# A change to a kernel

A Trainium2 kernel in raw Bass for eight cores. Each change is traced through the code before it is run; then its result is given, and at the end why.

## The inputs

From the reference program:

~~~python
kernel_name = 'mk_xattn_ffn_d1_seqx_r8_83caf0'
~~~

The reference program's inputs, by name, type and shape, before any split over the cores:

~~~text
x: float32 [32, 64, 512]
ctx_4096: float32 [32, 64, 512]
L0_xattn_Wq: float32 [512, 64]
L0_xattn_Wk: float32 [512, 64]
L0_xattn_Wv: float32 [512, 64]
L0_xattn_Wo: float32 [64, 512]
L0_xattn_bo: float32 [64]
L0_xattn_g: float32 [1, 64, 1]
L0_ffn_U_top: float32 [512, 64]
L0_ffn_S_top: float32 [64]
L0_ffn_Vh_top: float32 [64, 512]
L0_ffn_U_tail: float32 [512, 448]
L0_ffn_S_tail: float32 [448]
L0_ffn_Vh_tail: float32 [448, 512]
L0_ffn_U_tail_r: float32 [512, 4]
L0_ffn_S_tail_r: float32 [4]
L0_ffn_Vh_tail_r: float32 [4, 512]
L0_ffn_alpha: float32 [64]
L0_ffn_beta: float32 [64]
L0_ffn_D: float32 [4]
L0_ffn_R: float32 [4, 4]
L0_ffn_bias: float32 [512]
~~~

## The kernel

This version passes the check below. Parts that the changes do not touch are left out, as marked.

~~~python
from contextlib import ExitStack
import numpy as np
import concourse.bass as bass
from concourse import mybir
ALU = mybir.AluOpType
ACT = mybir.ActivationFunctionType
AX = mybir.AxisListType
F32 = mybir.dt.float32
F32R = mybir.dt.float32r
P = 128
CORES = 8
BATCH, C, N = 32 // CORES, 64, 512
HEADS, DH = 8, 64
HID = HEADS * DH
PAIRS = BATCH // 2
TILES = HID // P
CHUNKS = N // P
UNITS = BATCH * CHUNKS
R_TOP, R_INT = 64, 4
R_TILES = N // P
SCALE = float(DH) ** -0.5
LN_EPS = 1e-5
NORM_EPS = 1e-12
BANK = 512
R_GROUPS = (0, 32, 64)
R_ROWS = R_GROUPS[-1] + R_INT
COL_G, COL_BO, COL_S = 0, C, 2 * C
COL_ALPHA, COL_BETA, COLS = COL_S + R_TILES, COL_S + R_TILES + 1, COL_S + R_TILES + 2
R4_V, R4_U, R4_R, R4_S, R4_D = 0, N, 2 * N, 2 * N + R_ROWS, 2 * N + R_ROWS + 1
R4_COLS = R4_D + 1
def ordered(steps):
    names = [step.rstrip("0123456789") for step in steps.split()]
    return [(name, int(step[len(name):])) for name, step in zip(names, steps.split())]
TENSOR_ORDER = ordered("""
    warm_up0 k_logit0 warm_up1 k_turn0 k_logit1 k_turn1 q_logit0 vo_product0 k_turn2 q_shift0 k_logit2 q_shift1
    k_turn3 q_logit1 k_turn4 k_logit3 q_shift2 q_shift3 k_turn5 q_turn0 q_logit2 q_turn1 k_turn6 k_logit4 q_turn2
    k_turn7 q_logit3 q_turn3 m_product0 m_product1 q_turn4 k_turn8 k_logit5 q_logit4 k_turn9 m_product2 m_product3
    k_turn10 q_turn5 k_logit6 k_turn11 q_logit5 q_turn6 g_product0 k_turn12 q_turn7 k_logit7 k_turn13 o_all0 o_all1
    o_all2 o_all3 k_turn14 q_logit6 k_turn15 q_turn8 rank_left0 m_product4 m_product5 m_product6 m_product7 q_turn9
    o_turn0 q_logit7 q_turn10 g_product1 q_turn11 w_product0 w_product1 w_product2 w_product3 w_product4 w_product5
    w_product6 w_product7 w_product8 w_product9 w_product10 w_product11 x1_turn0 q_turn12 o_part1 q_turn13
    w_product12 o_turn1 q_turn14 w_product13 w_product14 w_product15 q_turn15 o_part2 o_part3 o_turn2 x1_turn1
    ffn_all0 o_turn3 ffn_all1 ffn_all2 ffn_all3 ffn_half0 x1_turn2 x1_turn3 ffn_half1 ffn_half2 ffn_half3 ffn_half4
    ffn_half5 ffn_half6 ffn_half7
""")
SCALAR_ORDER = ordered("""
    k_exponent0 k_exponent1 k_copy0 k_copy1 k_exponent2 k_exponent3 k_copy2 q_exponent0 q_exponent1 k_copy3
    k_exponent4 k_exponent5 vo_scale0 vo_scale1 k_copy4 q_exponent2 q_exponent3 k_copy5 q_copy0 k_exponent6
    k_exponent7 q_copy1 k_copy6 v_sum0 q_exponent4 q_copy2 k_copy7 k_exponent8 k_exponent9 q_copy3 v_centre0 v_sum1
    q_exponent5 q_exponent6 k_copy8 q_copy4 u_high0 k_copy9 k_exponent10 k_exponent11 q_exponent7 k_copy10 q_copy5
    m_copy0 u_high1 k_copy11 q_exponent8 k_exponent12 q_copy6 k_exponent13 k_copy12 q_copy7 rank_sum0 k_copy13
    q_exponent9 q_exponent10 k_exponent14 k_exponent15 v_centre1 v_high0 k_copy14 o_copy0 k_copy15 q_exponent11
    rank_right0 v_high1 q_copy8 v_sum2 v_sum3 v_centre2 v_centre3 q_copy9 m_copy1 v_high2 q_copy10 v_high3 u_high2
    u_high3 o_square0 q_exponent12 q_exponent13 w_high0 q_exponent14 q_copy11 q_copy12 w_high2 q_exponent15 o_copy1
    q_copy13 o_square1 x1_high0 q_copy14 q_copy15 w_high3 o_copy2 o_square2 o_copy3 o_square3 x1_high1 x1_high2
    x1_high3
""")
VECTOR_ORDER = ordered("""
    k_maximum0 k_maximum1 x_stats0 x_moments0 x_variance0 x_normal0 k_maximum2 k_maximum3 q_maximum0 q_maximum1
    q_total0 k_maximum4 k_maximum5 q_total1 q_inverse0 x_stats1 q_maximum2 q_maximum3 singular0 q_inverse1
    x_moments1 k_maximum6 k_maximum7 q_total2 q_total3 x_variance1 q_inverse2 q_inverse3 rank_scale0 q_maximum4
    q_maximum5 q_subtract4 q_subtract5 k_maximum8 k_maximum9 q_total4 k_inverse0 singular1 q_inverse4 q_maximum6
    q_maximum7 q_subtract6 q_subtract7 x_normal1 singular2 q_total5 offset0 q_total6 k_maximum10 q_inverse5
    k_maximum11 q_inverse6 q_maximum8 q_maximum9 q_subtract8 q_subtract9 q_total7 q_inverse7 k_maximum12 k_maximum13
    q_maximum10 gain0 q_maximum11 g_normal0 q_total8 q_inverse8 rank_scale1 q_subtract10 k_maximum14 k_maximum15
    q_total9 q_subtract11 rank_basis0 rank_basis1 rank_core0 q_inverse9 rank_core1 q_total10 q_maximum12 q_inverse10
    q_maximum13 rank_split0 q_subtract12 q_subtract13 q_total11 u_low0 rank_rest0 q_inverse11 rank_split1
    q_maximum14 u_low1 u_low2 u_low3 ssq_total0 q_total12 ssq_clamp0 w_low0 q_inverse12 o_gain0 k_inverse1
    q_maximum15 g_normal1 o_scale0 q_subtract14 q_subtract15 q_total13 q_total14 q_inverse13 w_high1 w_low1
    x1_stats0 q_inverse14 q_total15 w_low2 q_inverse15 ssq_total1 x1_bias0 x1_moments0 o_gain1 ssq_clamp1 residual1
    w_low3 x1_variance0 ssq_total2 ssq_clamp2 o_gain2 x1_stats1 ssq_total3 ssq_clamp3 o_gain3 x1_low1 residual2
    residual3 y_sum0 x1_stats2 x1_stats3 x1_low2 x1_low3 x1_moments1 x1_bias1 x1_variance1 x1_bias2 x1_bias3 y_sum1
    y_sum2
""")
POOL_ORDER = ordered("""
    x_rstd0 q_norm0 q_norm1 q_norm2 q_norm3 x_rstd1 q_norm4 q_norm5 q_norm6 q_norm7 g_bias0 q_norm8 v_low0 q_norm9
    q_norm10 v_low1 q_norm11 v_low2 v_low3 norm_pow0 q_norm12 residual0 g_bias1 q_norm13 q_norm14 q_norm15 x1_low0
    norm_pow1 x1_rstd0 norm_pow2 norm_pow3 x1_rstd1
""")
WARM_UPS = 8, 4
SHIFTED = 4
WHOLE_TURNS = 9
TAIL_PARTS = 4
def key_unit(k):
    return 2 * (k // (2 * TILES)) + k % 2, k % (2 * TILES) // 2
def query_unit(v):
    return 2 * (v // (2 * CHUNKS)) + v % 2, v % (2 * CHUNKS) // 2
def rows_of(b):
    return slice(b % 2 * C, (b % 2 + 1) * C)
def half(h):
    return slice(h * N // 2, (h + 1) * N // 2)
FIRST_C, FIRST_WK, FIRST_X, FIRST_WQ = range(4)
WK_PARTS = (slice(0, P), slice(P, HID))
def tail_part(n):
    return (0, 0, range(CHUNKS)) if n == 0 else (1, n - 1, (range(2), range(2, 3), range(3, 4))[n - 1])
def span(js):
    return slice(js[0] * P, (js[-1] + 1) * P)
def xattn_ffn(nc, first, second, vo_w, ctx_t, cols, r4, bias, v_t, u_t, x_t, out):
    es = ExitStack()
    with es:
        def sb(name, shape, dt=F32):
            return es.enter_context(nc.sbuf_tensor(name, shape, dt))
        def sem(name):
            return es.enter_context(nc.semaphore(name))
        def bank(name):
            return es.enter_context(nc.psum_tensor(name, [P, BANK], F32))
        ps_kl = [bank("ps_kl0"), bank("ps_kl1")]
        ps_kt = es.enter_context(nc.psum_tensor("ps_kt", [P, 2, BANK], F32))
        ps_q = [bank("ps_q0"), bank("ps_q1")]
        ps_qt = bank("ps_qt")
        ps_mo = bank("ps_mo")
        ident = sb("ident", [P, P])
        ident_r = sb("ident_r", [P, P], F32R)
        minus_half = sb("minus_half", [P, 2 * CHUNKS])
        scratch = sb("scratch", [P, 1])
        wk_sb = sb("wk_sb", [P, HID])
        wq_sb = sb("wq_sb", [P, HID])
        vo_sb = sb("vo_sb", [P, TILES, 2, C])
        VO = sb("VO", [P, HEADS, 2, C])
        cols_sb = sb("cols_sb", [P, COLS])
        s_tmp = sb("s_tmp", [R_TOP, 2])
        r4_sb = sb("r4_sb", [R_ROWS, R4_COLS])
        r4_tmp = sb("r4_tmp", [R_ROWS, 2])
        R_r = sb("R_r", [R_ROWS, R_ROWS], F32R)
        Bm_r = sb("Bm_r", [R_ROWS, N], F32R)
        rb_r = sb("rb_r", [R_ROWS, N], F32R)
        vr_r = sb("vr_r", [R_ROWS, N], F32R)
        bias_bc = sb("bias_bc", [P, N])
        g_row = sb("g_row", [P, C])
        bo_row = sb("bo_row", [P, C])
        v_sb = sb("v_sb", [P, R_TILES, N])
        u_sb = sb("u_sb", [P, R_TILES, N])
        v_mean = sb("v_mean", [P, R_TILES])
        vr_mean = sb("vr_mean", [R_ROWS, 1])
        V_hi = sb("V_hi", [P, R_TILES, N], F32R)
        V_lo = sb("V_lo", [P, R_TILES, N], F32R)
        U_hi = sb("U_hi", [P, R_TILES, N], F32R)
        U_lo = sb("U_lo", [P, R_TILES, N], F32R)
        c_in = sb("c_in", [P, PAIRS, N])
        x_nrm = sb("x_nrm", [P, PAIRS, N])
        ctxT = sb("ctxT", [P, BATCH, CHUNKS, C])
        x_pair = sb("x_pair", [P, PAIRS, N])
        xT = sb("xT", [P, PAIRS, N])
        st1 = sb("st1", [P, PAIRS, 6])
        mv1 = sb("mv1", [P, PAIRS, 2])
        var1 = sb("var1", [P, PAIRS])
        rstd1 = sb("rstd1", [P, PAIRS])
# ... lines 148 to 168 left out
        x1T_lo = [sb(f"x1T_lo{p}", [P, N], F32R) for p in range(PAIRS)]
        x1b = [sb(f"x1b{p}", [P, N]) for p in range(PAIRS)]
        st2 = sb("st2", [P, PAIRS, CHUNKS, 6])
        mv2 = sb("mv2", [P, PAIRS, 2])
# ... lines 173 to 175 left out
        with ExitStack() as early:
            ekT = [early.enter_context(nc.sbuf_tensor(f"ekT{b}", [P, CHUNKS, HID], F32)) for b in range(BATCH)]
# ... lines 178 to 185 left out
        vo_zero, vo_mm, vo_ok = sem("vo_zero"), sem("vo_mm"), sem("vo_ok")
        s_ok, g_row_ok, bo_row_ok, r4_ok = sem("s_ok"), sem("g_row_ok"), sem("bo_row_ok"), sem("r4_ok")
        rb_mm, rb_ok, vr_ok = sem("rb_mm"), sem("rb_ok"), sem("vr_ok")
        v_hi_ok, u_hi_ok, u_lo_ok = sem("v_hi_ok"), sem("u_hi_ok"), sem("u_lo_ok")
        v_mean_ok, v_cen_ok, vr_mean_ok = sem("v_mean_ok"), sem("v_cen_ok"), sem("vr_mean_ok")
        v_lo_ok = [sem(f"v_lo_ok{r}") for r in range(R_TILES)]
        core_ok, bm_ok, rank_ok, warm_ok = sem("core_ok"), sem("bm_ok"), sem("rank_ok"), sem("warm_ok")
        x_st, x_mv, x_var, x_rs = sem("x_st"), sem("x_mv"), sem("x_var"), sem("x_rs")
# ... lines 194 to 197 left out
        q_logits, q_max, q_shifted, q_exp = sem("q_logits"), sem("q_max"), sem("q_shifted"), sem("q_exp")
        q_sum, q_rec, q_norm, q_tr, q_less = sem("q_sum"), sem("q_rec"), sem("q_norm"), sem("q_tr"), sem("q_less")
        def sems(name):
            return [sem(f"{name}{p}") for p in range(PAIRS)]
# ... lines 202 to 215 left out
        def columns(n):
            return len(tail_part(n)[2]) * P
        def out_at(n):
            return slice(0, columns(n))
        def turned_at(n):
            return slice(0, N) if n == 0 else slice(N // 2, N // 2 + columns(n))
        def wait(eng, s, value):
            if value > 0:
                eng.wait_ge(s, value)
        def halves(p, h):
            return 2 if p == 0 else 2 * p + h + 1
        def channels(ap):
            return ap.rearrange("p (g c) -> p g c", c=C)
        def heads(ap):
            return ap.rearrange("p (h d) -> p h d", h=HEADS)
        block = es.enter_context(nc.Block())
        @block.sync
        def _(sp):
# ... lines 234 to 238 left out
            sp.dma_start(vo_sb[:], vo_w).then_inc(vo_in, 16)
            sp.dma_start(cols_sb[:], cols).then_inc(cols_in, 16)
            sp.dma_start(ctxT[:], ctx_t).then_inc(ctxT_in, 16)
            sp.dma_start(c_in[:, 1, :], second[:, 0, :]).then_inc(c_landed[1], 16)
            sp.dma_start(x_pair[:, 1, :], second[:, 1, :]).then_inc(x_landed[1], 16)
            sp.dma_start(r4_sb[:], r4).then_inc(r4_in, 16)
            sp.dma_start(v_sb[:], v_t).then_inc(v_in, 16)
            sp.dma_start(u_sb[:], u_t).then_inc(u_in, 16)
            sp.dma_start(bias_bc[:], bias.to_broadcast([P, N])).then_inc(bc_in, 16)
            sp.dma_start(xT[:], x_t).then_inc(xT_in, 16)
            sp.wait_ge(y_ok[0], 1)
            sp.dma_start(out[0], y[0][:]).then_inc(y_out, 16)
            for h in range(2):
                sp.wait_ge(y_ok[1], h + 1)
                sp.dma_start(out[1, :, half(h)], y[1][:, half(h)]).then_inc(y_out, 16)
            sp.wait_ge(y_out, 16 * 3)
        @block.gpsimd
        def _(pool):
            last = [(pool_const, 2)]
            def x_rstd(p):
                pool.wait_ge(x_var, p + 1)
                pool.tensor_tensor(rstd1[:, p:p + 1], var1[:, p:p + 1], minus_half[:, 0:1], ALU.pow).then_inc(x_rs, 1)
                last[0] = (x_rs, p + 1)
            def q_norm_(v):
                pool.wait_ge(q_rec, v + 1)
                wait(pool, q_tr, v - 1)
                pool.tensor_tensor(qn[v % 2][:], eq[v % 3][:], rec_q[:, v, :].unsqueeze(2).to_broadcast([P, HEADS, DH]),
                                   ALU.mult).then_inc(q_norm, 1)
                last[0] = (q_norm, v + 1)
            def v_low(r):
                pool.wait_ge(v_hi_ok, r + 1)
                pool.tensor_tensor(V_lo[:, r, :], v_sb[:, r, :], V_hi[:, r, :], ALU.subtract).then_inc(v_lo_ok[r], 1)
                last[0] = (v_lo_ok[r], 1)
            def norm_pow(n):
                p, at, js = tail_part(n)
                pool.wait_ge(ssq_ok[p], at + 1)
                chunks = slice(js[0], js[-1] + 1)
                pool.tensor_tensor(rnorm[:, p, chunks, :], ssq_c[:, p, chunks, :],
                                   minus_half[:, 0:2 * len(js)].rearrange("p (j b) -> p j b", b=2), ALU.pow).then_inc(rn_ok[p], 1)
                last[0] = (rn_ok[p], at + 1)
            def residual(_):
                pool.wait_ge(xT_in, 16)
                pool.wait_ge(os_ok, 1)
                pool.tensor_tensor(x1T[0][:], o_g[0][:], xT[:, 0, :], ALU.add).then_inc(x1_ok[0], 1)
                last[0] = (x1_ok[0], 1)
            def x1_low(_):
                pool.wait_ge(x1_hi_ok[0], 1)
                pool.tensor_tensor(x1T_lo[0][:], x1T[0][:], x1T_hi[0][:], ALU.subtract).then_inc(x1_lo_ok[0], 1)
                last[0] = (x1_lo_ok[0], 1)
            def g_bias(p):
                pool.wait_ge(bo_row_ok, 1)
                pool.wait_ge(gm_ok, p + 1)
                G = G_sb[:, p, :, :, :].rearrange("p t b o -> p (t b) o")
                pool.tensor_tensor(G, G, bo_row[:].unsqueeze(1).to_broadcast([P, 2 * TILES, C]), ALU.add).then_inc(g_sb, 1)
                last[0] = (g_sb, p + 1)
            def x1_rstd(p):
                pool.wait_ge(var_ok[p], 1)
                pool.tensor_tensor(rstd2[:, p:p + 1], var2[:, p:p + 1], minus_half[:, 0:1], ALU.pow).then_inc(rstd_ok[p], 1)
                last[0] = (rstd_ok[p], 1)
            pool.memset(ident[:], 0.0).then_inc(pool_const, 1)
            pool.memset(minus_half[:], -0.5).then_inc(pool_const, 1)
            pool.wait_ge(pool_const, 1)
            pool.affine_select(out=ident[:], in_=ident[:], compare_op=ALU.not_equal, fill=1.0, base=0,
                               pattern=[[-1, P]], channel_multiplier=1).then_inc(ident_ok, 1)
            pool.memset(VO[:], 0.0).then_inc(vo_zero, 1)
            steps = {"x_rstd": x_rstd, "q_norm": q_norm_, "v_low": v_low, "residual": residual, "norm_pow": norm_pow,
                     "g_bias": g_bias, "x1_low": x1_low, "x1_rstd": x1_rstd}
            for step, i in POOL_ORDER:
                steps[step](i)
        @block.tensor
        def _(pe):
            def k_logit(u):
                p, t = u // TILES, u % TILES
                at = slice(t * P, (t + 1) * P)
                wait(pe, k_exp, 2 * u)
                if u < 2:
                    pe.wait_ge(wk_in[u], 16)
                if t == 0:
                    pe.wait_ge(c_landed[p], 16)
                for b in range(2):
                    last = pe.matmul(ps_kl[b][:], wk_sb[rows_of(b), at], c_in[rows_of(b), p, :], start=True, stop=True)
                last.then_inc(k_logits, 2)
            def k_turn(k):
                if k == 0:
                    pe.wait_ge(ident_ok, 1)
                pe.wait_ge(k_exp, k + 1)
                wait(pe, k_sb, k)
                for j in range(CHUNKS):
                    for h in range(2):
                        r = slice(h * C, (h + 1) * C)
                        last = pe.transpose(ps_kt[:, h, j * C:(j + 1) * C], ek[k % 4][r, j * P:(j + 1) * P], ident[r, r])
                last.then_inc(k_tr, 1)
# ... lines 331 to 344 left out
            def g_product(p):
                pe.wait_ge(m_sb, p + 1)
                for t in range(TILES):
                    for h in range(2):
                        at = t * P + h * DH
                        last = pe.matmul(ps_mo[h * DH:(h + 1) * DH, t * P:(t + 1) * P], M_sb[:, at:at + DH],
                                         VO[:, 2 * t + h, :, :], start=True, stop=True)
                last.then_inc(g_mm, 1)
# ... lines 353 to 367 left out
            def q_shift(v):
                if v == 0:
                    pe.wait_ge(ident_ok, 2)
                pe.wait_ge(q_max, v + 1)
                pe.matmul(ps_q[v % 2][:], ident_r[:], neg_max_q[v % 2][:].unsqueeze(2).to_broadcast([P, HEADS, DH]),
                          start=False, stop=True, skip_group_check=True).then_inc(q_shifted, 1)
            def q_turn(v):
                pe.wait_ge(q_norm, v + 1)
                if v == 0:
                    pe.wait_ge(vo_ok, 4)
# ... lines 378 to 388 left out
            def o_product(p, t, bank_at, q_at):
                for b in range(2):
                    last = pe.matmul(bank_at[b * C:(b + 1) * C, :], G_sb[:, p, t, b, :], qT[2 * p + b][:, t, q_at],
                                     start=(t == 0), stop=(t == TILES - 1))
                return last
            def o_all(t):
                if t == 0:
                    wait(pe, q_sb, 2 * CHUNKS)
                    pe.wait_ge(g_sb, 1)
                last = o_product(0, t, o_bank[0], slice(0, N))
                if t == TILES - 1:
                    last.then_inc(o_mm[0], 1)
            def o_part(n):
                _, at, js = tail_part(n)
                wait(pe, q_sb, 2 * CHUNKS + 2 * (js[-1] + 1))
                if n == 1:
                    pe.wait_ge(g_sb, 2)
                elif n == 2:
                    pe.wait_ge(st_ok[0], 1)
                    pe.wait_ge(x1b_ok[0], 1)
                for t in range(TILES):
                    last = o_product(1, t, o_bank[n][:, out_at(n)], span(js))
                last.then_inc(o_mm[1], 1)
            def o_turn(n):
                p, at, js = tail_part(n)
                pe.wait_ge(o_ok[p], at + 1)
                if p == 0:
                    pe.wait_ge(q_sb, WHOLE_TURNS)
                ps = x1_bank[n][:, turned_at(n)]
                for i, j in enumerate(js):
                    last = pe.transpose(ps[:, i * P:(i + 1) * P], o_sb[p][:, j * P:(j + 1) * P], ident[:])
                last.then_inc(o_tr[p], 1)
            def x1_turn(n):
                p, at, js = tail_part(n)
                pe.wait_ge(x1_ok[p], at + 1)
                ps = x1_bank[n][:, out_at(n)]
                for i, j in enumerate(js):
                    last = pe.transpose(ps[:, i * P:(i + 1) * P], x1T[p][:, j * P:(j + 1) * P], ident[:])
                last.then_inc(x1_tr[p], 1)
            def w_product(n):
                i, r = n // R_TILES, n % R_TILES
                ps = w_bank[i % 2]
                if n == 0:
# ... lines 432 to 434 left out
                if i == 0:
                    pe.wait_ge(v_lo_ok[r], 1)
                    pe.wait_ge(u_lo_ok, r + 1)
                if r == 0 and i >= 2:
                    pe.wait_ge(w_lo_ok, i - 1)
                for a, b in ((V_hi, U_hi), (V_lo, U_hi), (V_hi, U_lo)):
                    pe.matmul(ps[:], a[:, r, i * P:(i + 1) * P], b[:, r, :], start=(r == 0 and a is V_hi and b is U_hi),
                              stop=False)
                if r == R_TILES - 1:
                    pe.matmul(ps[:], vr_r[:, i * P:(i + 1) * P], rb_r[:], start=False, stop=True).then_inc(w_mm, 1)
            def ffn_product(p, i, cols, bank_at):
                at = slice(i * P, (i + 1) * P)
                for a, b in ((x1T_hi, W_hi), (x1T_lo, W_hi), (x1T_hi, W_lo)):
                    last = pe.matmul(bank_at, a[p][:, at], b[:, i, cols], start=(i == 0 and a is x1T_hi and b is W_hi),
                                     stop=(i == CHUNKS - 1 and b is W_lo))
                return last
            def ffn_all(i):
                pe.wait_ge(x1_lo_ok[0], 1)
                pe.wait_ge(w_lo_ok, CHUNKS)
                last = ffn_product(0, i, slice(0, N), y_bank[:])
                if i == CHUNKS - 1:
                    last.then_inc(y_mm[0], 1)
            def ffn_half(n):
                i, h = n // 2, n % 2
                for q in range(1, TAIL_PARTS):
                    if tail_part(q)[2][0] == i:
                        pe.wait_ge(x1_lo_ok[1], q)
                pe.wait_ge(w_lo_ok, CHUNKS)
                if i == 0:
                    pe.wait_ge(*((q_exp, UNITS) if SHIFTED >= UNITS else (q_less, UNITS - SHIFTED)))
                last = ffn_product(1, i, half(h), y_half[h][:, half(h)])
                if i == CHUNKS - 1:
                    last.then_inc(y_mm[1], 1)
            def rank_left(_):
                pe.wait_ge(rank_ok, 2)
                pe.wait_ge(k_exp, UNITS - 1)
                pe.matmul(rb_bank[0:R_ROWS, :], R_r[:], Bm_r[:], start=True, stop=True).then_inc(rb_mm, 1)
            def vo_product(_):
                pe.wait_ge(vo_in, 16)
                for side, ps in ((0, ps_mo), (1, ps_qt)):
                    r = slice(side * DH, (side + 1) * DH)
                    for t in range(TILES):
                        for b in range(2):
                            last = pe.matmul(ps[b * C:(b + 1) * C, t * C:(t + 1) * C], vo_sb[r, t, 0, :], vo_sb[r, t, 1, :],
                                             start=True, stop=True)
                    last.then_inc(vo_mm, 1)
            def warm_up(n):
                pe.wait_ge(warm_ok, 1)
                for i in range(WARM_UPS[n]):
                    pe.matmul(ps_kt[:, 0, :], U_hi[:, 0, 0:P], U_hi[:, 0, :], start=True, stop=True)
            steps = {"k_logit": k_logit, "k_turn": k_turn, "m_product": m_product, "g_product": g_product,
                     "q_logit": q_logit, "q_shift": q_shift, "q_turn": q_turn, "o_all": o_all, "o_part": o_part,
                     "o_turn": o_turn, "x1_turn": x1_turn, "w_product": w_product,
                     "ffn_all": ffn_all, "ffn_half": ffn_half, "rank_left": rank_left,
                     "vo_product": vo_product, "warm_up": warm_up}
            for step, i in TENSOR_ORDER:
                steps[step](i)
        @block.scalar
        def _(act):
            def k_exponent(k):
                b, t = key_unit(k)
                act.wait_ge(k_max, k + 1)
                wait(act, k_tr, k - 3)
                act.activation(ek[k % 4][:], ps_kl[k % 2][:], ACT.Exp, bias=neg_max_k[:, k:k + 1],
                               accum_out=sum_k[:, b // 2, t, b % 2:b % 2 + 1]).then_inc(k_exp, 1)
            def k_copy(k):
                b, t = key_unit(k)
                act.wait_ge(k_tr, k + 1)
                act.activation(ekT[b][:, :, t * P:(t + 1) * P].rearrange("p j (h i) -> p j h i", h=2), ps_kt[:, :, 0:BANK // 2].rearrange("p h (j i) -> p j h i", j=CHUNKS),
                               ACT.Copy).then_inc(k_sb, 1)
            def vo_scale(side):
                if side == 0:
                    act.wait_ge(vo_zero, 1)
                act.wait_ge(vo_mm, side + 1)
                ps = (ps_mo, ps_qt)[side]
                for b in range(2):
                    r = slice(b * C, (b + 1) * C)
                    act.activation(VO[:].rearrange("p (t s) a o -> p t s a o", s=2)[r, :, side, b, :],
                                   ps[r, 0:TILES * C].rearrange("p (t o) -> p t o", t=TILES),
                                   ACT.Copy, scale=SCALE).then_inc(vo_ok, 1)
            def m_copy(p):
                act.wait_ge(m_mm, p + 1)
                act.activation(M_sb[:], ps_mo[:], ACT.Copy).then_inc(m_sb, 1)
            def q_exponent(v):
                if v < SHIFTED:
                    act.wait_ge(q_shifted, v + 1)
                    wait(act, q_norm, v - 2)
                    act.activation(eq[v % 3][:], heads(ps_q[v % 2][:]), ACT.Exp).then_inc(q_exp, 1)
                else:
                    act.wait_ge(q_less, v + 1 - SHIFTED)
                    act.activation(eq[v % 3][:], eq[v % 3][:], ACT.Exp).then_inc(q_exp, 1)
            def q_copy(v):
                act.wait_ge(q_tr, v + 1)
                b, j = query_unit(v)
                if v < WHOLE_TURNS:
                    act.activation(qT[b][:, :, j * P:(j + 1) * P], ps_qt[:].rearrange("p (t n) -> p t n", t=TILES),
                                   ACT.Copy).then_inc(q_sb, 1)
                else:
                    act.activation(qT[b][:, :, j * P:(j + 1) * P].rearrange("p t (h i) -> p t h i", h=2),
                                   ps_kt[:, :, 0:BANK // 2].rearrange("p h (t i) -> p t h i", t=TILES),
                                   ACT.Copy).then_inc(q_sb, 1)
            def v_sum(r):
                act.wait_ge(v_in, 16)
                wait(act, v_mean_ok, r)
                act.activation(x1b[0][:], v_sb[:, r, :], ACT.Copy, scale=-1.0 / N,
                               accum_out=v_mean[:, r:r + 1]).then_inc(v_mean_ok, 1)
            def v_centre(r):
                act.wait_ge(v_mean_ok, r + 1)
                act.activation(v_sb[:, r, :], v_sb[:, r, :], ACT.Identity, bias=v_mean[:, r:r + 1]).then_inc(v_cen_ok, 1)
            def v_high(r):
                act.wait_ge(v_cen_ok, r + 1)
                act.activation(V_hi[:, r, :], v_sb[:, r, :], ACT.Copy).then_inc(v_hi_ok, 1)
            def rank_sum(_):
                act.wait_ge(r4_in, 16)
                act.activation(x1b[1][0:R_ROWS, :], r4_sb[:, R4_V:R4_V + N], ACT.Copy, scale=-1.0 / N, accum_out=vr_mean[:]).then_inc(vr_mean_ok, 1)
            def rank_right(_):
                act.wait_ge(vr_mean_ok, 1)
                act.activation(vr_r[:], r4_sb[:, R4_V:R4_V + N], ACT.Identity, bias=vr_mean[:]).then_inc(vr_ok, 1)
            def u_high(r):
                if r == 0:
                    act.wait_ge(s_ok, 3)
                    act.wait_ge(u_in, 16)
                act.activation(U_hi[:, r, :], u_sb[:, r, :], ACT.Identity, scale=cols_sb[:, COL_S + r:COL_S + r + 1]).then_inc(u_hi_ok, 1)
            def o_copy(n):
                p, at, js = tail_part(n)
                act.wait_ge(o_mm[p], at + 1)
                act.activation(o_sb[p][:, span(js)], o_bank[n][:, out_at(n)], ACT.Copy).then_inc(o_ok[p], 1)
            def o_square(n):
                p, at, js = tail_part(n)
                act.wait_ge(o_tr[p], at + 1)
                act.activation(o_sq[p][:, span(js)], x1_bank[n][:, turned_at(n)], ACT.Square).then_inc(sq_ok[p], 1)
            def x1_high(n):
                p, at, js = tail_part(n)
                act.wait_ge(x1_ok[p], at + 1)
                act.activation(x1T_hi[p][:, span(js)], x1T[p][:, span(js)], ACT.Copy).then_inc(x1_hi_ok[p], 1)
            def w_high(i):
                act.wait_ge(w_mm, i + 1)
                act.wait_ge(m_mm, PAIRS)
                act.activation(W_hi[:, i, :], w_bank[i % 2][:], ACT.Copy).then_inc(w_hi_ok[i], 1)
            act.wait_ge(warm_ok, 1)
            act.activation(scratch[:], U_hi[:, 0, 0:1].bitcast(F32), ACT.Exp)
            steps = {"vo_scale": vo_scale, "k_exponent": k_exponent, "k_copy": k_copy, "m_copy": m_copy, "q_exponent": q_exponent,
                     "q_copy": q_copy, "v_sum": v_sum, "v_centre": v_centre, "v_high": v_high, "rank_sum": rank_sum, "rank_right": rank_right, "u_high": u_high, "o_copy": o_copy, "o_square": o_square,
                     "x1_high": x1_high, "w_high": w_high}
            for step, i in SCALAR_ORDER:
                steps[step](i)
        @block.vector
        def _(dve):
            def x_stats(p):
                dve.wait_ge(x_landed[p], 16)
                dve.bn_stats(st1[:, p, :], x_pair[:, p, :]).then_inc(x_st, 1)
            def x_moments(p):
                dve.wait_ge(x_st, p + 1)
                dve.bn_aggr(mv1[:, p, :], st1[:, p, :]).then_inc(x_mv, 1)
            def x_variance(p):
                dve.wait_ge(x_mv, p + 1)
                dve.tensor_scalar(var1[:, p:p + 1], mv1[:, p, 1:2], LN_EPS, None, ALU.add).then_inc(x_var, 1)
            def x_normal(p):
                dve.wait_ge(x_rs, p + 1)
                dve.tensor_scalar(x_nrm[:, p, :], x_pair[:, p, :], mv1[:, p, 0:1], rstd1[:, p:p + 1],
                                  ALU.subtract, ALU.mult).then_inc(x_nrm_ok, 1)
            def k_maximum(k):
                dve.wait_ge(k_logits, k + 1)
                dve.tensor_reduce(neg_max_k[:, k:k + 1], ps_kl[k % 2][:], AX.X, ALU.max, negate=True).then_inc(k_max, 1)
            def q_maximum(v):
                dve.wait_ge(q_logits, v + 1)
                if v < SHIFTED:
                    wait(dve, q_shifted, v - 1)
                    maxima = neg_max_q[v % 2]
                else:
                    maxima = neg_max_f[v % 2]
                dve.tensor_reduce(maxima[:], heads(ps_q[v % 2][:]), AX.X, ALU.max, negate=True).then_inc(q_max, 1)
            def q_subtract(v):
                dve.wait_ge(q_max, v + 1)
                wait(dve, q_norm, v - 2)
                dve.tensor_tensor(eq[v % 3][:], heads(ps_q[v % 2][:]), neg_max_f[v % 2][:].unsqueeze(2).to_broadcast([P, HEADS, DH]),
                                  ALU.add).then_inc(q_less, 1)
            def q_total(v):
                dve.wait_ge(q_exp, v + 1)
                dve.tensor_reduce(sum_q[:, v, :], eq[v % 3][:], AX.X, ALU.add).then_inc(q_sum, 1)
            def q_inverse(v):
                dve.wait_ge(q_sum, v + 1)
                dve.reciprocal(rec_q[:, v, :], sum_q[:, v, :]).then_inc(q_rec, 1)
            def k_inverse(p):
                dve.wait_ge(k_exp, 2 * TILES * (p + 1))
                dve.reciprocal(rec_k[:, p, :, :], sum_k[:, p, :, :]).then_inc(m_rec, 1)
            def g_normal(p):
                dve.wait_ge(m_rec, p + 1)
                dve.wait_ge(g_mm, p + 1)
                dve.tensor_tensor(G_sb[:, p, :, :, :], ps_mo[:].rearrange("p (t b o) -> p t b o", t=TILES, b=2),
                                  rec_k[:, p, :, :].unsqueeze(3).to_broadcast([P, TILES, 2, C]), ALU.mult).then_inc(gm_ok, 1)
            def gain(_):
                dve.wait_ge(cols_in, 16)
                dve.tensor_scalar(g_row[:], cols_sb[:, COL_G:COL_G + C], float(C) ** 0.5, None, ALU.mult).then_inc(g_row_ok, 1)
            def offset(_):
                dve.wait_ge(cols_in, 16)
                dve.tensor_scalar(bo_row[:], cols_sb[:, COL_BO:COL_BO + C], 1.0 / HEADS, None, ALU.mult).then_inc(bo_row_ok, 1)
            def singular(i):
                top = slice(0, R_TOP)
                if i == 0:
                    dve.wait_ge(cols_in, 16)
                    dve.tensor_tensor(s_tmp[:, 0:1], cols_sb[top, COL_S:COL_S + 1], cols_sb[top, COL_ALPHA:COL_ALPHA + 1],
                                      ALU.mult).then_inc(s_ok, 1)
                elif i == 1:
                    dve.wait_ge(s_ok, 1)
                    dve.tensor_tensor(s_tmp[:, 1:2], s_tmp[:, 0:1], cols_sb[top, COL_BETA:COL_BETA + 1],
                                      ALU.add).then_inc(s_ok, 1)
                else:
                    dve.wait_ge(s_ok, 2)
                    dve.tensor_scalar(cols_sb[top, COL_S:COL_S + 1], s_tmp[:, 1:2], 0.0, None, ALU.max).then_inc(s_ok, 1)
            def u_low(r):
                dve.wait_ge(u_hi_ok, r + 1)
                dve.scalar_tensor_tensor(out=U_lo[:, r, :], in0=u_sb[:, r, :], scalar=cols_sb[:, COL_S + r:COL_S + r + 1],
                                         in1=U_hi[:, r, :], op0=ALU.mult, op1=ALU.subtract).then_inc(u_lo_ok, 1)
            def rank_scale(i):
                if i == 0:
                    dve.wait_ge(r4_in, 16)
                    dve.tensor_scalar(r4_tmp[:, 0:1], r4_sb[:, R4_D:R4_D + 1], 0.0, None, ALU.max).then_inc(r4_ok, 1)
                else:
                    dve.wait_ge(r4_ok, 1)
                    dve.tensor_tensor(r4_tmp[:, 1:2], r4_sb[:, R4_S:R4_S + 1], r4_tmp[:, 0:1], ALU.mult).then_inc(r4_ok, 1)
            def rank_core(i):
                low = slice(R_GROUPS[2], R_GROUPS[2] + R_INT)
                if i == 0:
                    dve.wait_ge(r4_in, 16)
                    dve.tensor_copy(R_r[:], r4_sb[:, R4_R:R4_R + R_ROWS]).then_inc(core_ok, 1)
                else:
                    dve.wait_ge(core_ok, 1)
                    dve.tensor_tensor(R_r[low, :], r4_sb[low, R4_R:R4_R + R_ROWS], R_r[low, :], ALU.subtract).then_inc(rank_ok, 1)
            def rank_basis(i):
                low = slice(R_GROUPS[1], R_GROUPS[1] + R_INT)
                if i == 0:
                    dve.wait_ge(r4_ok, 2)
                    dve.tensor_scalar(Bm_r[:], r4_sb[:, R4_U:R4_U + N], r4_tmp[:, 1:2], None, ALU.mult).then_inc(bm_ok, 1)
                else:
                    dve.wait_ge(bm_ok, 1)
                    dve.scalar_tensor_tensor(out=Bm_r[low, :], in0=r4_sb[low, R4_U:R4_U + N], scalar=r4_tmp[low, 1:2],
                                             in1=Bm_r[low, :], op0=ALU.mult, op1=ALU.subtract).then_inc(rank_ok, 1)
            def rank_rest(_):
                low = slice(R_GROUPS[1], R_GROUPS[1] + R_INT)
                dve.wait_ge(vr_ok, 1)
                dve.scalar_tensor_tensor(out=vr_r[low, :], in0=r4_sb[low, R4_V:R4_V + N], scalar=vr_mean[low, :],
                                         in1=vr_r[low, :], op0=ALU.add, op1=ALU.subtract).then_inc(vr_ok, 1)
            def rank_split(i):
                low = slice(R_GROUPS[2], R_GROUPS[2] + R_INT)
                if i == 0:
                    dve.wait_ge(rb_mm, 1)
                    dve.tensor_copy(rb_r[:], rb_bank[0:R_ROWS, :]).then_inc(rb_ok, 1)
                else:
                    dve.wait_ge(rb_ok, 1)
                    dve.tensor_tensor(rb_r[low, :], rb_bank[low, :], rb_r[low, :], ALU.subtract).then_inc(rb_ok, 1)
            def o_gain(n):
                p, at, js = tail_part(n)
                if n == 0:
                    dve.wait_ge(g_row_ok, 1)
                dve.wait_ge(sq_ok[p], at + 1)
                dve.tensor_tensor(channels(o_g[p][:, span(js)]), channels(x1_bank[n][:, turned_at(n)]),
                                  g_row[:].unsqueeze(1).to_broadcast([P, 2 * len(js), C]), ALU.mult).then_inc(og_ok[p], 1)
            def ssq_total(n):
                p, at, js = tail_part(n)
                dve.wait_ge(sq_ok[p], at + 1)
                dve.tensor_reduce(ssq[:, p, js[0]:js[-1] + 1, :].rearrange("p j b -> p (j b)"), channels(o_sq[p][:, span(js)]),
                                  AX.X, ALU.add).then_inc(ssq_sum[p], 1)
            def ssq_clamp(n):
                p, at, js = tail_part(n)
                dve.wait_ge(ssq_sum[p], at + 1)
                dve.tensor_scalar(ssq_c[:, p, js[0]:js[-1] + 1, :], ssq[:, p, js[0]:js[-1] + 1, :],
                                  NORM_EPS ** 2, None, ALU.max).then_inc(ssq_ok[p], 1)
            def o_scale(_):
                dve.wait_ge(og_ok[0], 1)
                dve.wait_ge(rn_ok[0], 1)
                dve.tensor_tensor(channels(o_g[0][:]), channels(o_g[0][:]),
                                  rnorm[:, 0, :, :].rearrange("p j b -> p (j b)").unsqueeze(2).to_broadcast([P, 2 * CHUNKS, C]),
                                  ALU.mult).then_inc(os_ok, 1)
            def residual(n):
                _, at, js = tail_part(n)
                dve.wait_ge(xT_in, 16)
                dve.wait_ge(og_ok[1], at + 1)
                dve.wait_ge(rn_ok[1], at + 1)
                for j in js:
                    for b in range(2):
                        cols = slice(j * P + b * C, j * P + (b + 1) * C)
                        last = dve.scalar_tensor_tensor(out=x1T[1][:, cols], in0=o_g[1][:, cols], scalar=rnorm[:, 1, j, b:b + 1],
                                                        in1=xT[:, 1, cols], op0=ALU.mult, op1=ALU.add)
                last.then_inc(x1_ok[1], 1)
            def x1_stats(n):
                p, at, js = tail_part(n)
                dve.wait_ge(x1_tr[p], at + 1)
                ps = x1_bank[n][:, out_at(n)]
                for i, j in enumerate(js if p else (0,)):
                    dve.bn_stats(st2[:, p, j, :], ps[:, i * P:(i + 1) * P] if p else ps).then_inc(st_ok[p], 1)
            def x1_bias(n):
                p, at, js = tail_part(n)
                dve.wait_ge(bc_in, 16)
                dve.wait_ge(x1_tr[p], at + 1)
                dve.tensor_tensor(x1b[p][:, span(js)], x1_bank[n][:, out_at(n)], bias_bc[:, span(js)], ALU.add).then_inc(x1b_ok[p], 1)
            def x1_moments(p):
                parts = 1 if p == 0 else CHUNKS
                dve.wait_ge(st_ok[p], parts)
                dve.bn_aggr(mv2[:, p, :], st2[:, p, 0:parts, :]).then_inc(mv_ok[p], 1)
            def x1_variance(p):
                dve.wait_ge(mv_ok[p], 1)
                dve.tensor_scalar(var2[:, p:p + 1], mv2[:, p, 1:2], LN_EPS, None, ALU.add).then_inc(var_ok[p], 1)
            def x1_low(n):
                p, at, js = tail_part(n)
                dve.wait_ge(x1_hi_ok[p], at + 1)
                dve.tensor_tensor(x1T_lo[p][:, span(js)], x1T[p][:, span(js)], x1T_hi[p][:, span(js)],
                                  ALU.subtract).then_inc(x1_lo_ok[p], 1)
            def w_high(i):
                dve.wait_ge(w_mm, i + 1)
                dve.wait_ge(m_mm, PAIRS)
                dve.tensor_copy(W_hi[:, i, :], w_bank[i % 2][:]).then_inc(w_hi_ok[i], 1)
            def w_low(i):
                dve.wait_ge(w_hi_ok[i], 1)
                dve.tensor_tensor(W_lo[:, i, :], w_bank[i % 2][:], W_hi[:, i, :], ALU.subtract).then_inc(w_lo_ok, 1)
            def y_sum(n):
                p, cols = (0, slice(0, N)) if n == 0 else (1, half(n - 1))
                dve.wait_ge(x1b_ok[p], 1 if p == 0 else TAIL_PARTS - 1)
                dve.wait_ge(rstd_ok[p], 1)
                dve.wait_ge(y_mm[p], max(n, 1))
                ps = y_bank if p == 0 else y_half[n - 1]
                dve.scalar_tensor_tensor(out=y[p][:, cols], in0=ps[:, cols], scalar=rstd2[:, p:p + 1],
                                         in1=x1b[p][:, cols], op0=ALU.mult, op1=ALU.add).then_inc(y_ok[p], 1)
            dve.memset(U_hi[:, 0, :].bitcast(F32), 0.0).then_inc(warm_ok, 1)
            dve.wait_ge(ident_ok, 1)
            dve.tensor_copy(ident_r[:], ident[:]).then_inc(ident_ok, 1)
            steps = {"x_stats": x_stats, "x_moments": x_moments,
                     "x_variance": x_variance, "x_normal": x_normal,
                     "k_maximum": k_maximum, "q_maximum": q_maximum, "q_subtract": q_subtract,
                     "q_total": q_total, "q_inverse": q_inverse, "k_inverse": k_inverse,
                     "g_normal": g_normal, "gain": gain, "singular": singular, "u_low": u_low, "rank_scale": rank_scale,
                     "rank_core": rank_core, "rank_basis": rank_basis, "rank_split": rank_split, "rank_rest": rank_rest, "ssq_clamp": ssq_clamp,
                     "o_gain": o_gain, "ssq_total": ssq_total, "o_scale": o_scale, "residual": residual, "x1_bias": x1_bias, "offset": offset, "x1_stats": x1_stats, "x1_moments": x1_moments,
                     "x1_variance": x1_variance, "x1_low": x1_low, "w_high": w_high, "w_low": w_low, "y_sum": y_sum}
            for step, i in VECTOR_ORDER:
                steps[step](i)
def build():
    nc = bass.Bass("TRN2", target_bir_lowering=False)
    def arg(name, shape):
        return nc.dram_tensor(name, shape, F32, kind="ExternalInput").ap()
    out = nc.dram_tensor("out", [PAIRS, P, N], F32, kind="ExternalOutput").ap()
    xattn_ffn(nc, arg("first", [P, 4, N]), arg("second", [P, 2, N]), arg("vo_w", [P, TILES, 2, C]),
              arg("ctx_t", [P, BATCH, CHUNKS, C]), arg("cols", [P, COLS]), arg("r4", [R_ROWS, R4_COLS]),
              arg("bias", [1, N]), arg("v_t", [P, R_TILES, N]), arg("u_t", [P, R_TILES, N]),
              arg("x_t", [P, PAIRS, N]), out)
    return nc
def kernel(x, ctx_4096, L0_xattn_Wq, L0_xattn_Wk, L0_xattn_Wv, L0_xattn_Wo, L0_xattn_bo, L0_xattn_g, L0_ffn_U_top,
           L0_ffn_S_top, L0_ffn_Vh_top, L0_ffn_U_tail, L0_ffn_S_tail, L0_ffn_Vh_tail, L0_ffn_U_tail_r,
           L0_ffn_S_tail_r, L0_ffn_Vh_tail_r, L0_ffn_alpha, L0_ffn_beta, L0_ffn_D, L0_ffn_R, L0_ffn_bias):
    from concourse.bass_utils import run_bass_kernel_spmd
    f32 = np.float32
    x, ctx = np.asarray(x), np.asarray(ctx_4096)
    def twice(a):
        return np.concatenate([a, a], axis=-2)
    def rows_first(a):
        return np.ascontiguousarray(np.asarray(a).reshape(-1, P, a.shape[-1]).transpose(1, 0, 2))
# ... lines 791 to 796 left out
    cols[:, COL_BO:COL_BO + C] = np.asarray(L0_xattn_bo)
    cols[:, COL_S:COL_S + R_TILES] = np.concatenate([np.asarray(L0_ffn_S_top), np.asarray(L0_ffn_S_tail)]).reshape(R_TILES, P).T
    cols[0:R_TOP, COL_ALPHA] = np.asarray(L0_ffn_alpha)
    cols[0:R_TOP, COL_BETA] = np.asarray(L0_ffn_beta)
    r4 = np.zeros((R_ROWS, R4_COLS), f32)
    for at in R_GROUPS:
# ... lines 803 to 808 left out
        r4[rows, R4_D] = np.asarray(L0_ffn_D)
    shared = {"vo_w": vo_w, "cols": cols, "r4": r4, "bias": np.asarray(L0_ffn_bias).reshape(1, N), "v_t": v_t, "u_t": u_t}
    maps = []
    for c in range(CORES):
# ... lines 813 to 823 left out
~~~

## The check

Each version is built for the chip and then run in the instruction-level simulator with its race detector on. The run must end, and the outputs must be finite and agree with the reference within bounds. A version can fail by a data race, a semaphore race, a deadlock, NaN or inf, wrong values, a read of memory that it has not written, or a refusal by the build. The simulator fills memory that was never written with NaN and refuses most reads of bytes that still belong to an earlier tile.

## Change 1, to the kernel above

~~~diff
--- before.py
+++ after.py
@@ -56,26 +56,10 @@
     x1_high3
 """)
 VECTOR_ORDER = ordered("""
-    k_maximum0 k_maximum1 x_stats0 x_moments0 x_variance0 x_normal0 k_maximum2 k_maximum3 q_maximum0 q_maximum1
-    q_total0 k_maximum4 k_maximum5 q_total1 q_inverse0 x_stats1 q_maximum2 q_maximum3 singular0 q_inverse1
-    x_moments1 k_maximum6 k_maximum7 q_total2 q_total3 x_variance1 q_inverse2 q_inverse3 rank_scale0 q_maximum4
-    q_maximum5 q_subtract4 q_subtract5 k_maximum8 k_maximum9 q_total4 k_inverse0 singular1 q_inverse4 q_maximum6
-    q_maximum7 q_subtract6 q_subtract7 x_normal1 singular2 q_total5 offset0 q_total6 k_maximum10 q_inverse5
-    k_maximum11 q_inverse6 q_maximum8 q_maximum9 q_subtract8 q_subtract9 q_total7 q_inverse7 k_maximum12 k_maximum13
-    q_maximum10 gain0 q_maximum11 g_normal0 q_total8 q_inverse8 rank_scale1 q_subtract10 k_maximum14 k_maximum15
-    q_total9 q_subtract11 rank_basis0 rank_basis1 rank_core0 q_inverse9 rank_core1 q_total10 q_maximum12 q_inverse10
-    q_maximum13 rank_split0 q_subtract12 q_subtract13 q_total11 u_low0 rank_rest0 q_inverse11 rank_split1
-    q_maximum14 u_low1 u_low2 u_low3 ssq_total0 q_total12 ssq_clamp0 w_low0 q_inverse12 o_gain0 k_inverse1
-    q_maximum15 g_normal1 o_scale0 q_subtract14 q_subtract15 q_total13 q_total14 q_inverse13 w_high1 w_low1
-    x1_stats0 q_inverse14 q_total15 w_low2 q_inverse15 ssq_total1 x1_bias0 x1_moments0 o_gain1 ssq_clamp1 residual1
-    w_low3 x1_variance0 ssq_total2 ssq_clamp2 o_gain2 x1_stats1 ssq_total3 ssq_clamp3 o_gain3 x1_low1 residual2
-    residual3 y_sum0 x1_stats2 x1_stats3 x1_low2 x1_low3 x1_moments1 x1_bias1 x1_variance1 x1_bias2 x1_bias3 y_sum1
-    y_sum2
+    k_maximum0 k_maximum1 x_stats0 x_moments0 x_variance0 x_normal0 k_maximum2 k_maximum3 q_maximum0 q_maximum1 q_total0 k_maximum4 k_maximum5 q_total1 q_inverse0 x_stats1 q_maximum2 q_maximum3 singular0 singular1 singular2 singular3 q_inverse1 x_moments1 k_maximum6 k_maximum7 q_total2 q_total3 x_variance1 q_inverse2 q_inverse3 rank_scale0 q_maximum4 q_maximum5 q_subtract4 q_subtract5 k_maximum8 k_maximum9 q_total4 k_inverse0 q_inverse4 q_maximum6 q_maximum7 q_subtract6 q_subtract7 x_normal1 q_total5 offset0 q_total6 k_maximum10 q_inverse5 k_maximum11 q_inverse6 q_maximum8 q_maximum9 q_subtract8 q_subtract9 q_total7 q_inverse7 k_maximum12 k_maximum13 q_maximum10 gain0 q_maximum11 g_normal0 q_total8 q_inverse8 rank_scale1 q_subtract10 k_maximum14 k_maximum15 q_total9 q_subtract11 rank_basis0 rank_basis1 rank_core0 q_inverse9 rank_core1 q_total10 q_maximum12 q_inverse10 q_maximum13 rank_split0 q_subtract12 q_subtract13 q_total11 rank_rest0 q_inverse11 rank_split1 q_maximum14 ssq_total0 q_total12 ssq_clamp0 w_low0 q_inverse12 o_gain0 k_inverse1 q_maximum15 g_normal1 o_scale0 q_subtract14 q_subtract15 q_total13 q_total14 q_inverse13 w_high1 w_low1 x1_stats0 q_inverse14 q_total15 w_low2 q_inverse15 ssq_total1 x1_bias0 x1_moments0 o_gain1 ssq_clamp1 residual1 w_low3 x1_variance0 ssq_total2 ssq_clamp2 o_gain2 x1_stats1 ssq_total3 ssq_clamp3 o_gain3 x1_low1 residual2 residual3 y_sum0 x1_stats2 x1_stats3 x1_low2 x1_low3 x1_moments1 x1_bias1 x1_variance1 x1_bias2 x1_bias3 y_sum1 y_sum2
 """)
 POOL_ORDER = ordered("""
-    x_rstd0 q_norm0 q_norm1 q_norm2 q_norm3 x_rstd1 q_norm4 q_norm5 q_norm6 q_norm7 g_bias0 q_norm8 v_low0 q_norm9
-    q_norm10 v_low1 q_norm11 v_low2 v_low3 norm_pow0 q_norm12 residual0 g_bias1 q_norm13 q_norm14 q_norm15 x1_low0
-    norm_pow1 x1_rstd0 norm_pow2 norm_pow3 x1_rstd1
+    x_rstd0 q_norm0 q_norm1 q_norm2 q_norm3 x_rstd1 q_norm4 q_norm5 q_norm6 q_norm7 g_bias0 q_norm8 v_low0 q_norm9 q_norm10 v_low1 q_norm11 v_low2 v_low3 u_low0 u_low1 u_low2 u_low3 norm_pow0 q_norm12 residual0 g_bias1 q_norm13 q_norm14 q_norm15 x1_low0 norm_pow1 x1_rstd0 norm_pow2 norm_pow3 x1_rstd1
 """)
 WARM_UPS = 8, 4
 SHIFTED = 4
@@ -119,6 +103,7 @@
         VO = sb("VO", [P, HEADS, 2, C])
         cols_sb = sb("cols_sb", [P, COLS])
         s_tmp = sb("s_tmp", [R_TOP, 2])
+        s_mean = sb("s_mean", [P, R_TILES])
         r4_sb = sb("r4_sb", [R_ROWS, R4_COLS])
         r4_tmp = sb("r4_tmp", [R_ROWS, 2])
         R_r = sb("R_r", [R_ROWS, R_ROWS], F32R)
@@ -269,6 +254,10 @@
                 pool.wait_ge(v_hi_ok, r + 1)
                 pool.tensor_tensor(V_lo[:, r, :], v_sb[:, r, :], V_hi[:, r, :], ALU.subtract).then_inc(v_lo_ok[r], 1)
                 last[0] = (v_lo_ok[r], 1)
+            def u_low(r):
+                pool.wait_ge(u_hi_ok, r + 1)
+                pool.tensor_tensor(U_lo[:, r, :], u_sb[:, r, :], U_hi[:, r, :], ALU.subtract).then_inc(u_lo_ok, 1)
+                last[0] = (u_lo_ok, r + 1)
             def norm_pow(n):
                 p, at, js = tail_part(n)
                 pool.wait_ge(ssq_ok[p], at + 1)
@@ -301,7 +290,7 @@
             pool.affine_select(out=ident[:], in_=ident[:], compare_op=ALU.not_equal, fill=1.0, base=0,
                                pattern=[[-1, P]], channel_multiplier=1).then_inc(ident_ok, 1)
             pool.memset(VO[:], 0.0).then_inc(vo_zero, 1)
-            steps = {"x_rstd": x_rstd, "q_norm": q_norm_, "v_low": v_low, "residual": residual, "norm_pow": norm_pow,
+            steps = {"x_rstd": x_rstd, "q_norm": q_norm_, "v_low": v_low, "u_low": u_low, "residual": residual, "norm_pow": norm_pow,
                      "g_bias": g_bias, "x1_low": x1_low, "x1_rstd": x1_rstd}
             for step, i in POOL_ORDER:
                 steps[step](i)
@@ -534,13 +523,16 @@
                                    ps_kt[:, :, 0:BANK // 2].rearrange("p h (t i) -> p t h i", t=TILES),
                                    ACT.Copy).then_inc(q_sb, 1)
             def v_sum(r):
+                if r == 0:
+                    act.wait_ge(s_ok, 4)
                 act.wait_ge(v_in, 16)
                 wait(act, v_mean_ok, r)
-                act.activation(x1b[0][:], v_sb[:, r, :], ACT.Copy, scale=-1.0 / N,
+                act.activation(x1b[0][:], v_sb[:, r, :], ACT.Identity, scale=s_mean[:, r:r + 1],
                                accum_out=v_mean[:, r:r + 1]).then_inc(v_mean_ok, 1)
             def v_centre(r):
                 act.wait_ge(v_mean_ok, r + 1)
-                act.activation(v_sb[:, r, :], v_sb[:, r, :], ACT.Identity, bias=v_mean[:, r:r + 1]).then_inc(v_cen_ok, 1)
+                act.activation(v_sb[:, r, :], v_sb[:, r, :], ACT.Identity, bias=v_mean[:, r:r + 1],
+                               scale=cols_sb[:, COL_S + r:COL_S + r + 1]).then_inc(v_cen_ok, 1)
             def v_high(r):
                 act.wait_ge(v_cen_ok, r + 1)
                 act.activation(V_hi[:, r, :], v_sb[:, r, :], ACT.Copy).then_inc(v_hi_ok, 1)
@@ -552,9 +544,8 @@
                 act.activation(vr_r[:], r4_sb[:, R4_V:R4_V + N], ACT.Identity, bias=vr_mean[:]).then_inc(vr_ok, 1)
             def u_high(r):
                 if r == 0:
-                    act.wait_ge(s_ok, 3)
                     act.wait_ge(u_in, 16)
-                act.activation(U_hi[:, r, :], u_sb[:, r, :], ACT.Identity, scale=cols_sb[:, COL_S + r:COL_S + r + 1]).then_inc(u_hi_ok, 1)
+                act.activation(U_hi[:, r, :], u_sb[:, r, :], ACT.Copy).then_inc(u_hi_ok, 1)
             def o_copy(n):
                 p, at, js = tail_part(n)
                 act.wait_ge(o_mm[p], at + 1)
@@ -639,13 +630,12 @@
                     dve.wait_ge(s_ok, 1)
                     dve.tensor_tensor(s_tmp[:, 1:2], s_tmp[:, 0:1], cols_sb[top, COL_BETA:COL_BETA + 1],
                                       ALU.add).then_inc(s_ok, 1)
+                elif i == 3:
+                    dve.wait_ge(s_ok, 3)
+                    dve.tensor_scalar(s_mean[:], cols_sb[:, COL_S:COL_S + R_TILES], -1.0 / N, None, ALU.mult).then_inc(s_ok, 1)
                 else:
                     dve.wait_ge(s_ok, 2)
                     dve.tensor_scalar(cols_sb[top, COL_S:COL_S + 1], s_tmp[:, 1:2], 0.0, None, ALU.max).then_inc(s_ok, 1)
-            def u_low(r):
-                dve.wait_ge(u_hi_ok, r + 1)
-                dve.scalar_tensor_tensor(out=U_lo[:, r, :], in0=u_sb[:, r, :], scalar=cols_sb[:, COL_S + r:COL_S + r + 1],
-                                         in1=U_hi[:, r, :], op0=ALU.mult, op1=ALU.subtract).then_inc(u_lo_ok, 1)
             def rank_scale(i):
                 if i == 0:
                     dve.wait_ge(r4_in, 16)
@@ -762,7 +752,7 @@
                      "x_variance": x_variance, "x_normal": x_normal,
                      "k_maximum": k_maximum, "q_maximum": q_maximum, "q_subtract": q_subtract,
                      "q_total": q_total, "q_inverse": q_inverse, "k_inverse": k_inverse,
-                     "g_normal": g_normal, "gain": gain, "singular": singular, "u_low": u_low, "rank_scale": rank_scale,
+                     "g_normal": g_normal, "gain": gain, "singular": singular, "rank_scale": rank_scale,
                      "rank_core": rank_core, "rank_basis": rank_basis, "rank_split": rank_split, "rank_rest": rank_rest, "ssq_clamp": ssq_clamp,
                      "o_gain": o_gain, "ssq_total": ssq_total, "o_scale": o_scale, "residual": residual, "x1_bias": x1_bias, "offset": offset, "x1_stats": x1_stats, "x1_moments": x1_moments,
                      "x1_variance": x1_variance, "x1_low": x1_low, "w_high": w_high, "w_low": w_low, "y_sum": y_sum}
~~~

### Trace

**Step 1. Hunks.**
1. VECTOR_ORDER: `singular1`, `singular2` and a new `singular3` follow `singular0`; `u_low0`..`u_low3` leave.
2. POOL_ORDER: `u_low0`..`u_low3` follow `v_low3`, before `norm_pow0`.
3. New buffer `s_mean` [128, 4] F32, 16 bytes per partition.
4. Pool `u_low(r)`: `u_sb` minus `U_hi` into `U_lo`, increments `u_lo_ok`. Added to Pool's `steps`.
5. `v_sum`: waits `s_ok` 4 at r = 0; Identity with scale `s_mean[:, r]`. `v_centre`: adds scale `cols_sb[:, COL_S + r]`.
6. `u_high`: loses the `s_ok` wait; becomes a Copy.
7. `singular(3)`: writes `s_mean`. DVE `u_low` is removed, also from its `steps`.

**Step 2. The singular chain.** Does each branch take the right index and count? i=0 waits `cols_in` 16, `s_ok` becomes 1. i=1 waits 1, becomes 2. i=2 falls to `else` because the test `elif i == 3` stands before it; it waits 2, rewrites rows 0..63 of column COL_S, becomes 3. i=3 waits 3 and reads all 128 rows of columns COL_S..COL_S+3. Rows 64..127 and the other three columns come from the `cols` DMA, whose full count DVE waited for at i=0. The same-engine reads are each behind a semaphore, which matters because the Trainium skill's Vector page says the DRAIN does not make a same-engine read-after-write safe. `dve.wait_ge(s_ok, 3)` closes it. Only DVE increments `s_ok`, so no other increment can meet a wait on it.

**Step 3. First read of `s_mean` and `cols_sb` on ACT.** `v_sum(0)` waits `s_ok` 4, met only after `singular3` completes. `v_sum(1..3)` sit later in the same stream, behind that wait. `v_centre(0)` comes after `v_sum0` in SCALAR_ORDER, so `cols_sb` is final, including the DMA rows, through DVE's `cols_in` wait. All four columns of `s_mean` are written by one instruction and indices r = 0..3 fit. Closed by `act.wait_ge(s_ok, 4)`.

**Step 4. Can that wait deadlock?** ACT reaches `v_sum0` after `k_exponent7`, which waits `k_max` 8, hence `k_maximum7`. In the new DVE order `k_maximum7` stands behind `singular3`. So DVE has issued `singular3` already by then; it depends only on `cols_in`, and SP issues that DMA before its first printed wait. DVE's earlier `q_total1` needs `q_exp` 2 and `q_maximum3` needs `q_shifted` 2; ACT's `q_exponent0` and `q_exponent1` precede `v_sum0`. No cycle here.

**Step 5. Arithmetic.** Before, each row of U carried its s: V centred as v − mean(v), U as s·u. Now `s_mean` = −s/512; the accumulator of `v_sum` gives −s·mean(v); `v_centre` gives s·v − s·mean(v). The ScalarE page gives func(scale·in + bias), so scale and bias combine in that order. U is now plain u. Per tile row the product (s·v_c)·u is unchanged. Row partition and tile r index both V and U with the same `COL_S + r`, and contraction is over that partition. The remainders: `V_lo` takes scaled `v_sb` minus `V_hi`, and `U_lo` takes plain `u_sb` minus plain `U_hi`. Is s applied twice anywhere? The only remaining uses of column COL_S are `singular` and `v_centre`; the rank path uses `r4`. Values agree up to rounding.

**Step 6. In-place scaling of `v_sb`.** Could `v_centre(r)` overwrite what `v_sum` still reads? It waits `v_mean_ok` r+1, incremented by `v_sum(r)` itself. `v_high(r)` waits `v_cen_ok`, and Pool's `v_low` waits `v_hi_ok`. Each tile is scaled once, and no `v_sum` reads a scaled tile.

**Step 7. Pool's `u_low`.** The operands are all SBUF, so the PSUM ban does not touch it; the types are F32, F32R to F32R, and ALU.subtract is an ordinary two-input operation. `u_sb` landing: ACT waited `u_in` 16 in `u_high(0)` before incrementing `u_hi_ok`; Pool waits `u_hi_ok` r+1. For r=0 it waits 1, for r=3 it waits 4. Neighbours on Pool: `v_low3` writes `V_lo`, `norm_pow0` reads `ssq_c`; no bytes are shared and every operand starts at partition 0, so each core keeps to its own partitions and the lack of a barrier between Q7 cores does not matter here. Only Pool now increments `u_lo_ok`, reaching 4; the GPSIMD queue is per-core FIFO and an instruction's completion joins all eight cores. PE's `pe.wait_ge(u_lo_ok, r + 1)` therefore covers `U_lo` tiles 0..r, and `U_hi` through Pool's own wait.

**Step 8. Does Pool's new position block?** `u_low3` needs `u_high3`, and ACT must first pass `q_copy10`, i.e. `q_tr` 11 from `q_turn10`, needing `q_norm` 11. Pool issues `q_norm10` before `v_low1`. `m_copy1` needs `m_product7`, and PE reaches it before `q_turn9`; `v_high3`, already needed by `v_low3`, is just before `u_high2`. PE's `q_turn11` needs `q_norm11`, before `v_low2` in Pool. Then w_product0..3 take `u_lo_ok` 1..4, `w_high0` takes `w_mm` 1, and DVE's `w_low0` follows. `norm_pow0` needs `ssq_clamp0`, which DVE issues before `w_low0`; its source `o_square0` follows `u_high3` on ACT and needs only `o_turn0`, ahead of w_product0. `q_norm12` needs `q_inverse12`, after `w_low0`, which in turn needs `u_low3`, ahead of both in Pool. A middle trip: w_product8 waits `w_lo_ok` 1, from `w_low0`; met. Parts of `w_product`, `q_logit`, `q_turn` and `m_product` are left out; their waits are unchanged.

**Step 9. Waits that left with DVE's `u_low`.** It held `u_hi_ok` waits, which put DVE after ACT's `v_sum3` and `rank_sum0`. Both write junk to `x1b`, later written by DVE's `x1_bias`. Is that order lost? `ssq_total0` waits `sq_ok[0]` 1 from `o_square0`, which follows them all in ACT's strict FIFO, and `x1_bias0` stands behind it. Closed. DVE's `u_low1` also came after `rank_rest0` and `rank_split1`, so `u_lo_ok` used to imply `vr_r` and `rb_r` for PE. The waits at `n == 0` in `w_product` are left out, and whether they name `vr_ok` and `rb_ok` is not visible. No printed line waits for the second count of either, so no finding rests on this.

**Step 10. `U_hi` tile 0.** Warm-up matmuls read it and `u_high0` overwrites it; `s_ok` is no longer waited there. ACT passed `k_copy0` on `k_tr` 1, from `k_turn0`; matmuls complete in program order, and `warm_up1` precedes `k_turn1`, whose `k_tr` 2 `k_copy1` awaited. `v_sum0`'s `s_ok` wait also precedes. Closed.

**Step 11. Weighing.** No fault was found in the printed lines. The riskiest new access is ACT's read of `s_mean` and the rewritten `cols_sb`, closed by `act.wait_ge(s_ok, 4)`. Next is Pool's write of `U_lo`, closed by PE's `u_lo_ok` wait. What remains open is the left-out wait on the rank operands. The forecast is a pass.

Verdict before the run: it passes the check (chance of passing: 89 in 100).

### Result

The version passed the check.

## Why change 1 passed

A near version deadlocked:

~~~text
DeadlockException: Deadlock detected!
simulate(): machine quiescent with 5 timeline(s) still parked — deadlock:
  Core 0: DVE waits for ACT, ACT waits for DVE.
  Core 0: DVE is stuck at I-1083 (EventSemaphore, just before kernel.py:605): q_exp (Sem159) is 4 and must be >= 5. ACT I-840 (Activation, kernel.py:514) would add 1, but comes 4 instructions after I-836, where ACT is stuck; 11 more instructions would add to it.
  Core 0: ACT is stuck at I-836 (EventSemaphore, just before kernel.py:530): s_ok (Sem119) is 1 and must be >= 4. DVE I-1088 (TensorTensor, kernel.py:631) would add 1, but comes 5 instructions after I-1083, where DVE is stuck; 2 more instructions would add to it.
[cut]
~~~

From that version to this one:

~~~diff
--- before.py
+++ after.py
@@ -57,5 +57,5 @@
 """)
 VECTOR_ORDER = ordered("""
-    k_maximum0 k_maximum1 x_stats0 x_moments0 x_variance0 x_normal0 k_maximum2 k_maximum3 q_maximum0 q_maximum1 q_total0 k_maximum4 k_maximum5 q_total1 q_inverse0 x_stats1 q_maximum2 q_maximum3 singular0 q_inverse1 x_moments1 k_maximum6 k_maximum7 q_total2 q_total3 x_variance1 q_inverse2 q_inverse3 rank_scale0 q_maximum4 q_maximum5 q_subtract4 q_subtract5 k_maximum8 k_maximum9 q_total4 k_inverse0 singular1 q_inverse4 q_maximum6 q_maximum7 q_subtract6 q_subtract7 x_normal1 singular2 singular3 q_total5 offset0 q_total6 k_maximum10 q_inverse5 k_maximum11 q_inverse6 q_maximum8 q_maximum9 q_subtract8 q_subtract9 q_total7 q_inverse7 k_maximum12 k_maximum13 q_maximum10 gain0 q_maximum11 g_normal0 q_total8 q_inverse8 rank_scale1 q_subtract10 k_maximum14 k_maximum15 q_total9 q_subtract11 rank_basis0 rank_basis1 rank_core0 q_inverse9 rank_core1 q_total10 q_maximum12 q_inverse10 q_maximum13 rank_split0 q_subtract12 q_subtract13 q_total11 rank_rest0 q_inverse11 rank_split1 q_maximum14 ssq_total0 q_total12 ssq_clamp0 w_low0 q_inverse12 o_gain0 k_inverse1 q_maximum15 g_normal1 o_scale0 q_subtract14 q_subtract15 q_total13 q_total14 q_inverse13 w_high1 w_low1 x1_stats0 q_inverse14 q_total15 w_low2 q_inverse15 ssq_total1 x1_bias0 x1_moments0 o_gain1 ssq_clamp1 residual1 w_low3 x1_variance0 ssq_total2 ssq_clamp2 o_gain2 x1_stats1 ssq_total3 ssq_clamp3 o_gain3 x1_low1 residual2 residual3 y_sum0 x1_stats2 x1_stats3 x1_low2 x1_low3 x1_moments1 x1_bias1 x1_variance1 x1_bias2 x1_bias3 y_sum1 y_sum2
+    k_maximum0 k_maximum1 x_stats0 x_moments0 x_variance0 x_normal0 k_maximum2 k_maximum3 q_maximum0 q_maximum1 q_total0 k_maximum4 k_maximum5 q_total1 q_inverse0 x_stats1 q_maximum2 q_maximum3 singular0 singular1 singular2 singular3 q_inverse1 x_moments1 k_maximum6 k_maximum7 q_total2 q_total3 x_variance1 q_inverse2 q_inverse3 rank_scale0 q_maximum4 q_maximum5 q_subtract4 q_subtract5 k_maximum8 k_maximum9 q_total4 k_inverse0 q_inverse4 q_maximum6 q_maximum7 q_subtract6 q_subtract7 x_normal1 q_total5 offset0 q_total6 k_maximum10 q_inverse5 k_maximum11 q_inverse6 q_maximum8 q_maximum9 q_subtract8 q_subtract9 q_total7 q_inverse7 k_maximum12 k_maximum13 q_maximum10 gain0 q_maximum11 g_normal0 q_total8 q_inverse8 rank_scale1 q_subtract10 k_maximum14 k_maximum15 q_total9 q_subtract11 rank_basis0 rank_basis1 rank_core0 q_inverse9 rank_core1 q_total10 q_maximum12 q_inverse10 q_maximum13 rank_split0 q_subtract12 q_subtract13 q_total11 rank_rest0 q_inverse11 rank_split1 q_maximum14 ssq_total0 q_total12 ssq_clamp0 w_low0 q_inverse12 o_gain0 k_inverse1 q_maximum15 g_normal1 o_scale0 q_subtract14 q_subtract15 q_total13 q_total14 q_inverse13 w_high1 w_low1 x1_stats0 q_inverse14 q_total15 w_low2 q_inverse15 ssq_total1 x1_bias0 x1_moments0 o_gain1 ssq_clamp1 residual1 w_low3 x1_variance0 ssq_total2 ssq_clamp2 o_gain2 x1_stats1 ssq_total3 ssq_clamp3 o_gain3 x1_low1 residual2 residual3 y_sum0 x1_stats2 x1_stats3 x1_low2 x1_low3 x1_moments1 x1_bias1 x1_variance1 x1_bias2 x1_bias3 y_sum1 y_sum2
 """)
 POOL_ORDER = ordered("""
~~~

ACT's `v_sum0` now needs the scaled singular values and waits `act.wait_ge(s_ok, 4)`. It stands in ACT's in-order stream ahead of `q_exponent4`. This wait is safe only if DVE can finish all four `singular` steps without anything ACT issues after `v_sum0`.

The line that secures this is the new order `singular0 singular1 singular2 singular3 q_inverse1`. What DVE runs before it needs at most `q_exp` 2, from `q_total1`, `k_exp` 4, through `k_logit2` for `k_maximum5`, and `k_sb` 3, through `k_turn3` ahead of `q_logit1` for `q_maximum2`; `q_exponent0`, `q_exponent1`, `k_exponent3` and `k_copy2` all precede `v_sum0`.

The near version kept `singular1` behind `q_total4 k_inverse0`, and `singular2 singular3` later still. There `q_total4` waits `q_exp` 5, the count that `q_exponent4` adds, just after `v_sum0`. Its run shows that cycle: DVE parked with `q_exp` at 4, ACT parked with `s_ok` at 1 of 4, and the next increment, DVE I-1088, five instructions beyond the one DVE is stuck at.

The rule comes from code and message: each stream issues in order, so a wait must be met by steps that do not lie behind it. The values stay the same up to rounding because s moves from U to V, through `v_centre` and `s_mean`, and `u_low` subtracts the unscaled `U_hi` from plain `u_sb`.

The trace in hindsight. The forecast was right. Step 4 decided it: `k_exponent7` needs `k_maximum7`, which stands behind `singular3`, and of `q_exp` the earlier DVE steps need only 2. Both recount correctly. Its test did not name `q_total4`, the step at which the near version stuck.

Steps 8 and 9 leaned partly on left-out lines: the body of `m_product`, and the waits of `w_product` at `n == 0` for `vr_r` and `rb_r`. The pass settles that doubt for the checker: no race was reported after `u_low` left DVE. It does not settle it for the chip (not run).

To carry over. When a change gives an early step on one in-order engine a new wait on another engine's chain, check that every step of that chain stands ahead of anything on its own engine that needs work issued after the wait; here all four `singular` steps ahead of `q_total4`.
